# A change to a kernel

A Trainium2 kernel in raw Bass. Each change is traced through the code before it is run; then its result is given, and at the end why.

## The inputs

From the reference program:

~~~python
kernel_name = 'mk_xattn_seq_d2_seqx_r8_09b8d9'
~~~

The reference program's inputs, by name, type and shape:

~~~text
x: float32 [16, 128, 256]
ctx_2048: float32 [16, 128, 256]
L0_xattn_Wq: float32 [128, 128]
L0_xattn_Wk: float32 [128, 128]
L0_xattn_Wv: float32 [128, 128]
L0_xattn_Wo: float32 [128, 128]
L0_xattn_ln_q_g: float32 [128]
L0_xattn_ln_q_b: float32 [128]
L0_xattn_ln_kv_g: float32 [128]
L0_xattn_ln_kv_b: float32 [128]
L0_xattn_ffn_ln_g: float32 [128]
L0_xattn_ffn_ln_b: float32 [128]
L0_xattn_W1: float32 [128, 256]
L0_xattn_b1: float32 [256]
L0_xattn_W2: float32 [256, 128]
L0_xattn_b2: float32 [128]
L1_xattn_ln1_w: float32 [256]
L1_xattn_ln1_b: float32 [256]
L1_xattn_ln2_w: float32 [256]
L1_xattn_ln2_b: float32 [256]
L1_xattn_maa_x: float32 [256]
L1_xattn_maa_w1: float32 [256, 160]
L1_xattn_maa_w2: float32 [5, 32, 256]
L1_xattn_maa_stack: float32 [1, 5, 256]
L1_xattn_time_decay: float32 [256]
L1_xattn_td_w1: float32 [256, 64]
L1_xattn_td_w2: float32 [64, 256]
L1_xattn_u: float32 [32, 8, 1]
L1_xattn_Wr: float32 [256, 256]
L1_xattn_Wk: float32 [256, 256]
L1_xattn_Wv: float32 [256, 256]
L1_xattn_Wg: float32 [256, 256]
L1_xattn_Wo: float32 [256, 256]
L1_xattn_gn_w: float32 [256]
L1_xattn_gn_b: float32 [256]
L1_xattn_ffn_maa_k: float32 [256]
L1_xattn_ffn_maa_r: float32 [256]
L1_xattn_Wfk: float32 [256, 256]
L1_xattn_Wfr: float32 [256, 256]
L1_xattn_Wfv: float32 [256, 256]
~~~

## The kernel

This version passes the check below. Parts that the changes do not touch are left out, as marked.

~~~python
import math
import numpy as np
import concourse.bass as bass
from concourse import mybir
from contextlib import ExitStack
F32 = mybir.dt.float32
BF16 = mybir.dt.bfloat16
ACT = mybir.ActivationFunctionType
ALU = mybir.AluOpType
AX_X = mybir.AxisListType.X
NB, C, T = 16, 128, 256
H0, D0 = 16, 8
# ... lines 13 to 16 left out
ROWS = D0 * NTERM
NTILE = H0 // 2
# ... lines 19 to 24 left out
SLOTS = 4
# ... lines 26 to 28 left out
        self.slot = c % SLOTS
        self.use = it + c // SLOTS
def need(engine, sem, value):
    if isinstance(value, int) and value <= 0:
        return
    engine.wait_ge(sem, value)
def attention(nc, env):
    sb, pb, sem, W = env["sb"], env["pb"], env["sem"], env["in"]
# ... lines 37 to 42 left out
    stats = sb("stats", [128, 4, 6], F32)
    mv = sb("mv", [128, 4, 2], F32)
    rstd = sb("rstd", [128, 4], F32)
    xn = sb("xn", [128, 4, 128], F32)
# ... lines 47 to 49 left out
    KS = [sb(f"KS{s}", [128, NTILE, T], BF16) for s in range(SLOTS)]
    QS = [sb(f"QS{s}", [128, 2, NTILE, T], BF16) for s in range(SLOTS)]
# ... lines 52 to 65 left out
    va_set, stack_set = sem("va_set"), sem("stack_set")
    x_in = [sem(f"x_in{s}") for s in range(SLOTS)]
    pos_added = sem("pos_added")
    tokens_ready = sem("tokens_ready")
    stats_done, aggr_done, var_done = sem("stats_done"), sem("aggr_done"), sem("var_done")
    rstd_ready, normed = sem("rstd_ready"), sem("normed")
    channels_ready, qkvT_ready = sem("channels_ready"), sem("qkvT_ready")
    qk_ready, v_ready = sem("qk_ready"), sem("v_ready")
    part1_done, rest_done, part2_done, part3_done = sem("part1_done"), sem("rest_done"), sem("part2_done"), sem("part3_done")
    va_ready = sem("va_ready")
    q_kept = [sem(f"q_kept{s}") for s in range(SLOTS)]
    stack_out = [sem(f"stack_out{s}") for s in range(SLOTS)]
    stack_in = [sem(f"stack_in{s}") for s in range(SLOTS)]
    m_in = [sem(f"m_in{s}") for s in range(SLOTS)]
    raw_out = [sem(f"raw_out{s}") for s in range(SLOTS)]
    smax_ready, max_done = sem("smax_ready"), sem("max_done")
    mhigh_done, mparts_ready, mT_psum, mT_ready = sem("mhigh_done"), sem("mparts_ready"), sem("mT_psum"), sem("mT_ready")
    scores_ready, exp_done, pv_done, raw_ready = sem("scores_ready"), sem("exp_done"), sem("pv_done"), sem("raw_ready")
# ... lines 84 to 92 left out
    def iterations(engine, run, then={}):
        for v in range(-3, 1 + SLOTS):
            run(plan(0, v, True))
        with engine.Fori(1, NB // SLOTS - 1) as it:
            for c in range(1, 1 + SLOTS):
                run(plan(it, c, False))
        for v in range(NB - SLOTS + 1, NB + 2):
            run(plan(0, v, True))
            if v in then:
                then[v]()
# ... lines 103 to 106 left out
    def tensor(pe):
        def run(p):
            for s in range(UNITS):
# ... lines 110 to 130 left out
                if prev and u % 2 == 1:
                    kb, tp, _ = cunit(u)
# ... lines 133 to 157 left out
                if s == 6 and a_:
                    pe.wait_ge(normed, a_.n + 1)
# ... lines 160 to 175 left out
    def scalar(act):
# ... lines 177 to 180 left out
        def run(p):
            if p["x"]:
# ... lines 183 to 187 left out
                act.dma_start(xin[x.slot][:, :, :], W["x_ctx"][bass.ds(x.n, 1), :, :, :].rearrange("o c w t -> (o c) w t")).then_inc(x_in[x.slot], 16)
# ... lines 189 to 237 left out
    def vector(dve, then):
        def run(p):
            for s in range(UNITS):
# ... lines 241 to 263 left out
                if s == 4 and a:
# ... lines 265 to 268 left out
                    last.then_inc(normed, 1)
                if s == 12 and a:
                    dve.wait_ge(part1_done, a.n + 1)
                    need(dve, part3_done, a.n)
                    nc.vector.tensor_tensor(rest[:, :, :], M0[:, :].rearrange("p (w t) -> p w t", w=2),
                                            parts[a.slot][:, :, 0, :], ALU.subtract).then_inc(rest_done, 1)
                if s == UNITS - 1 and p["b"]:
# ... lines 276 to 280 left out
                    nc.vector.tensor_tensor(mparts[:, :, 1, :], mx[:, :, :], mparts[:, :, 0, :], ALU.subtract).then_inc(mparts_ready, 1)
        iterations(dve, run, then)
    def gpsimd(pool):
        def run(p):
            a, x = p["a"], p["x"]
            if a:
                pool.wait_ge(aggr_done, a.n + 1)
                need(pool, normed, a.n)
                nc.gpsimd.tensor_tensor(rstd[:, :], mv[:, :, 1], epst[:, 0:4], ALU.add).then_inc(var_done, 1)
                pool.wait_ge(var_done, a.n + 1)
                nc.gpsimd.tensor_tensor(rstd[:, :], rstd[:, :], half[:, 0:4], ALU.pow).then_inc(rstd_ready, 1)
            if x:
                pool.wait_ge(x_in[x.slot], x.use * 16 + 16)
# ... lines 294 to 296 left out
                nc.gpsimd.tensor_tensor(xpe[x.slot][:, :, :], xin[x.slot][:, :, :], pe_tab[:, :, :], ALU.add).then_inc(pos_added, 1)
            if a:
                pool.wait_ge(rest_done, a.n + 1)
                part = parts[a.slot]
                nc.gpsimd.tensor_tensor(part[:, :, 1, :], rest[:, :, :], zero[:, :, :].broadcast_to((128, 2, T)), ALU.add).then_inc(part2_done, 1)
                pool.wait_ge(part2_done, a.n + 1)
                nc.gpsimd.tensor_tensor(part[:, :, 2, :], rest[:, :, :], part[:, :, 1, :], ALU.subtract).then_inc(part3_done, 1)
# ... lines 304 to 308 left out
    def tables(sp):
        sp.dma_start(pe_tab[:, :, :], W["pos"].unsqueeze(1).broadcast_to((128, 2, T))).then_inc(consts_in, 16)
        for dst, src in ((wq, "L0_xattn_Wq"), (wk, "L0_xattn_Wk"), (wv, "L0_xattn_Wv")):
            sp.dma_start(dst[:, :], W[src]).then_inc(consts_in, 16)
        sp.dma_start(lnc[:, :], W["ln"]).then_inc(consts_in, 16)
    def sync(sp, then):
        def run(p):
# ... lines 316 to 318 left out
            if l:
# ... lines 320 to 323 left out
                for w in range(2):
                    view = scr["stack"][l.slot, w].rearrange("(hh t d) m q -> hh (d m) t q", hh=2, d=D0)
                    for hh in range(2):
                        rows = slice(64 * hh, 64 * hh + ROWS)
                        dst = KS[l.slot][rows, :, :] if w else QS[l.slot][rows, hh, :, :]
                        sp.dma_start(dst, view[hh]).then_inc(stack_in[l.slot], 16)
# ... lines 330 to 332 left out
            if a:
# ... lines 334 to 337 left out
                dst, part = scr["stack"][a.slot], parts[a.slot]
                for w, m, n, p0 in ((0, 0, 3, 0), (0, 3, 2, 1), (0, 5, 1, 2), (1, 0, 3, None), (1, 3, 2, None), (1, 5, 1, None)):
                    src = part[:, w, 0:n, :] if p0 is None else part[:, w, p0:p0 + 1, :].broadcast_to((128, n, T))
                    sp.dma_start(dst[w, :, m:m + n, :], src).then_inc(stack_out[a.slot], 16)
# ... lines 342 to 351 left out
FP = 2
NPAIR = NB // FP
# ... lines 354 to 358 left out
        self.slot = c % 2
        self.use = it + c // 2
def feed_forward(nc, env):
    sb, pb, sem, W, scr = env["sb"], env["pb"], env["sem"], env["in"], env["dram"]
    ident, half, epst = env["ident"], env["half"], env["epst"]
    wo, w1, w2, fvec = env["f_wo"], env["f_w1"], env["f_w2"], env["f_vec"]
    keep = env["keep"]
# ... lines 366 to 370 left out
    xn = sb("f_xn", [128, 4, 128], F32)
# ... lines 372 to 376 left out
    stats, mv, rstd = sb("f_stats", [128, 4, 6], F32), sb("f_mv", [128, 4, 2], F32), sb("f_rstd", [128, 4], F32)
    first = sb("f_first", [128, 1], F32)
# ... lines 379 to 381 left out
    den_in, den_done, den_out = sem("den_in"), sem("den_done"), sem("den_out")
    f_in = [sem(f"f_in{s}") for s in range(2)]
    f_kept = [sem(f"f_kept{s}") for s in range(2)]
    f_ctx, f_y, f_r, f_tok = sem("f_ctx_ready"), sem("f_y_ready"), sem("f_r_ready"), sem("f_tokens_ready")
    f_stats, f_aggr, f_var, f_rstd = sem("f_stats_done"), sem("f_aggr_done"), sem("f_var_done"), sem("f_rstd_ready")
    f_normed, f_chan, f_h = sem("f_normed"), sem("f_channels_ready"), sem("f_h_ready")
    f_hid, f_ge, f_ff, f_out, f_rk = sem("f_hidden_ready"), sem("f_gelu_ready"), sem("f_ff_ready"), sem("f_out_ready"), sem("f_r_biased")
    IN = 6 * 16
    def plan(it, c, static):
        def pair(off):
            return Pair(it, c + off) if not static or 0 <= c + off < NPAIR else None
        return pair(1), pair(0), pair(-1), pair(-2)
    def iterations(engine, run, then):
        for v in (0, 1):
            run(*plan(0, v, True))
            for step in then.get(v, ()):
                step()
        with engine.Fori(1, NPAIR // 2 - 1) as it:
            for c in (0, 1):
                run(*plan(it, c, False))
        for v in range(NPAIR - 2, NPAIR + 2):
            run(*plan(0, v, True))
            for step in then.get(v, ()):
                step()
# ... lines 406 to 447 left out
    def gpsimd(pool, then):
        def context(a):
            pool.wait_ge(f_in[a.slot], a.use * IN + IN)
            need(pool, f_y, a.n - 1)
            nc.gpsimd.tensor_tensor(cn[a.slot][:, :], ctx_t[a.slot][:, :, :].rearrange("p b q -> p (b q)"),
                                    rden[a.slot][:, :, :].rearrange("p b q -> p (b q)"), ALU.mult).then_inc(f_ctx, 1)
        def run(nxt, a, b, c):
            if nxt:
                context(nxt)
            if a:
                pool.wait_ge(f_aggr, a.n + 1)
                nc.gpsimd.tensor_tensor(rstd[:, :], mv[:, :, 1], epst[:, 0:4], ALU.add).then_inc(f_var, 1)
                pool.wait_ge(f_var, a.n + 1)
                nc.gpsimd.tensor_tensor(rstd[:, :], rstd[:, :], half[:, 0:4], ALU.pow).then_inc(f_rstd, 1)
        context(Pair(0, 0))
        iterations(pool, run, then)
    def tensor(pe, then):
        def run(nxt, a, b, c):
# ... lines 466 to 494 left out
    def scalar(act, then):
        def run(nxt, a, b, c):
# ... lines 497 to 513 left out
    def vector(dve, then):
        def run(nxt, a, b, c):
            if a:
                dve.wait_ge(f_y, a.n + 1)
                nc.vector.tensor_tensor(r[a.slot][:, :], Y[:, :], q_t[a.slot][:, :, :].rearrange("p b q -> p (b q)"), ALU.add).then_inc(f_r, 1)
# ... lines 519 to 529 left out
            if c:
# ... lines 531 to 533 left out
                nc.vector.tensor_tensor(o[c.slot][:, :, :].rearrange("p b q -> p (b q)"), O[:, :], rk[c.slot][:, :], ALU.add).then_inc(f_out, 1)
            if a:
                need(dve, f_out, a.n - 1)
                dve.wait_ge(f_r, a.n + 1)
                nc.vector.tensor_scalar(rk[a.slot][:, :], r[a.slot][:, :], fvec[:, 2:3], None, ALU.add).then_inc(f_rk, 1)
                dve.wait_ge(f_rstd, a.n + 1)
                need(dve, f_chan, a.n)
                for j in range(4):
                    last = nc.vector.tensor_scalar(xn[:, j, :], t1[a.slot][:, j, :], mv[:, j, 0:1], rstd[:, j:j + 1], ALU.subtract, ALU.mult)
                last.then_inc(f_normed, 1)
        iterations(dve, run, {1: [lambda: invert(dve, 1)], **then})
    return {"tensor": tensor, "scalar": scalar, "vector": vector, "gpsimd": gpsimd, "sync": sync,
            "early_denominators": early_denominators, "early_pairs": early_pairs, "invert": invert, "kept": kept}
L1, E1, H1, S1 = 128, 256, 32, 8
EB = E1 // 128
GB = 2
NG = NB // GB
NMIX, DM, DD = 5, 32, 64
JH = 4
VECS = ("ln1_w", "ln1_b", "maa_x", "stack0", "stack1", "stack2", "stack3", "stack4", "time_decay", "u", "gn_w", "gn_b",
        "ln2_w", "ln2_b", "ffn_maa_k", "ffn_maa_r")
MIX_K, MIX_W, MIX_V, MIX_R, MIX_G = range(NMIX)
MIX_ORDER = (MIX_W, MIX_K, MIX_V, MIX_R, MIX_G)
def early_tiles(keep):
    N = GB * L1
    x_in = [keep(f"g_xin{i}", [128, GB, E1], F32) for i in range(2)]
# ... lines 560 to 569 stand in the diff
    w, vec, hvec = env["g_w"], env["g_vec"], env["g_hvec"]
    maa1, maa2, maa2b, td1, td2 = env["g_maa1"], env["g_maa2"], env["g_maa2b"], env["g_td1"], env["g_td2"]
    headsum, centre, headmean, hsel = env["g_headsum"], env["g_centre"], env["g_headmean"], env["g_hsel"]
    N = GB * L1
    def v(name, eb):
        return vec[:, eb, VECS.index(name):VECS.index(name) + 1]
    def t3(name):
        return sb(name, [128, EB, N], F32)
    def two(name):
        return [t3(f"{name}{i}") for i in range(2)]
    def bl(ap):
# ... lines 581 to 587 stand in the diff
    tdh = sb("g_tdh", [DD, N], F32)
    ew = t3("g_ew")
    wS, kT, vT, rT = two("g_wS"), two("g_k"), two("g_v"), two("g_r")
    s0 = [sb(f"g_s0_{i}", [128, EB, S1, GB], F32) for i in range(2)]
    UN = [(hb, jq) for jq in range(S1 // JH) for hb in range(EB)]
    NU = len(UN)
    vbc = [sb(f"g_vbc{i}", [128, JH, N], F32) for i in range(NU)]
    aS = [sb(f"g_a{i}", [128, JH, N], F32) for i in range(2)]
    SS = [sb(f"g_S{i}", [128, JH, N], F32) for i in range(2)]
    gth, ruk = t3("g_gth"), t3("g_ruk")
    gs, og = two("g_gs"), two("g_og")
    xres = [sb(f"g_xres{i}", [128, GB, E1], F32) for i in range(2)]
    st0 = [sb(f"g_st0_{i}", [128, EB, GB], F32) for i in range(2)]
# ... lines 601 to 608 stand in the diff
        return bank[:, :].rearrange("p (a n) -> p a n", a=EB)
    FEAT, MIX, PROJ_A, PROJ_B, STATE, T6, T7 = pb[0], pb[1:3], pb[3], pb[4], pb[5], pb[6], pb[7]
    def feat(g):
        return T7 if isinstance(g.n, int) and g.n == 0 else FEAT
    NM = NMIX * EB
    def mix_bank(g, i):
        return pair(MIX[((g.slot * NM + i) // EB) % 2])[:, i % EB, :]
    def mix_buffer(g, i):
        return z[(g.slot * NM + i) % NZ][:, :]
    decay_set = sem("g_decay_set")
# ... lines 619 to 627 stand in the diff
    def plan(it, c, static):
        def group(off):
            return Pair(it, c + off) if not static or 0 <= c + off < NG else None
        return group(2), group(1) if not (static and c == -1) else None, group(0), group(-1), group(-2)
    def iterations(engine, run):
        for c in range(-1, 4):
            run(*plan(0, c, True))
        with engine.Fori(2, NG // 2 - 1) as it:
            for c in (0, 1):
                run(*plan(it, c, False))
        for c in range(NG - 2, NG + 2):
            run(*plan(0, c, True))
    first = Pair(0, 0)
    def sync(sp, kept):
        def x_rows(g):
            return scr["x1"][bass.ds(g.n * GB, GB), :, :].rearrange("b l e -> l b e")
        def small(name, g):
            return W[name][bass.ds(g.n, 1), :, :].rearrange("o p x -> (o p) x")
        def load_front(g):
            src, src_st = x_rows(g), small("st1", g)
            need(sp, s["edge"], g.n - 1)
            need(sp, s["normed"], g.n - 1)
            sp.dma_start(x_in[g.slot][:, :, :], src).then_inc(x_ready[g.slot], 16)
            sp.dma_start(st1[g.slot][:, :, :].rearrange("p a b -> p (a b)"), src_st).then_inc(x_ready[g.slot], 16)
        def run(x, e, f, m, t):
            if m:
                src, src_st = x_rows(m), small("st0", m)
                need(sp, s["edgec"], m.n - 1)
# ... lines 656 to 660 left out
            if f:
# ... lines 662 to 664 left out
                sp.wait_ge(s["evac"], f.n * PJ + J_V + 1)
# ... lines 666 to 668 left out
                for i, (hb, jq) in enumerate(UN):
                    need(sp, s["kv"], f.n * NU - NU + i + 1)
                    src = scr["v"][f.slot, 16 * hb:16 * hb + 16, jq].rearrange("h j n -> h (j n)")
                    sp.dma_start(vbc[i][:, :, :].rearrange("p j n -> p (j n)"), src.unsqueeze(1).broadcast_to((16, S1, JH * N))).then_inc(g_vin[i], 16)
            if t:
                dst = W["out"][bass.ds(t.n * GB, GB), :, :].rearrange("b l e -> l b e")
                sp.wait_ge(s["fin"], t.n + 1)
                sp.dma_start(dst, out_t[t.slot][:, :, :]).then_inc(g_out[t.slot], 16)
        kept(sp, 1)
        load_front(Pair(0, 0))
        kept(sp, NPAIR)
        iterations(sp, run)
        for i in range(2):
            sp.wait_ge(g_out[i], NG // 2 * 16)
    def gpsimd(pool):
        def rsqrt(n, i, aggr, var, done):
            _, mv, rstd = norms[i]
            pool.wait_ge(s[aggr], n + 1)
            nc.gpsimd.tensor_tensor(rstd[:, :], mv[:, :, 1], epst[:, 0:GB], ALU.add).then_inc(s[var], 1)
            pool.wait_ge(s[var], n + 1)
            nc.gpsimd.tensor_tensor(rstd[:, :], rstd[:, :], half[:, 0:GB], ALU.pow).then_inc(s[done], 1)
        def shift(n, src, dst, ready, edge, done):
            pool.wait_ge(s[ready], n + 1)
            pool.wait_ge(s[edge], n + 1)
            for eb in range(EB):
                last = nc.gpsimd.tensor_tensor(bl(dst[:, eb, :]), src[:, eb, :, 0:L1], src[:, eb, :, 1:L1 + 1], ALU.subtract)
            last.then_inc(s[done], 1)
        def scale(e):
# ... lines 697 to 703 stand in the diff
                if not f:
                    return
                for i in range(i0, i1):
                    mix, eb = MIX_ORDER[i // EB], i % EB
                    pool.wait_ge(s["z"], f.n * NM + i + 1)
                    nc.gpsimd.tensor_tensor(bl(xm[mix][f.slot][:, eb, :]), bl(mix_buffer(f, i)), xa[f.slot][:, eb, :, 1:L1 + 1], ALU.add).then_inc(s["xm"], 1)
            def key_value(i):
                if not m:
                    return
                hb = UN[i][0]
                if i == 0:
                    pool.wait_ge(s["evac"], m.n * PJ + J_K + 1)
                pool.wait_ge(g_vin[i], m.n * 16 + 16)
                need(pool, s["summed"], m.n * NU + i - 1)
                key = bl(kT[m.slot][:, hb, :])[:, :, 0:L1 - 1].unsqueeze(1).broadcast_to((128, JH, GB, L1 - 1))
                a4 = aS[i % 2][:, :, :].rearrange("p j (b l) -> p j b l", b=GB)
                v4 = vbc[i][:, :, :].rearrange("p j (b l) -> p j b l", b=GB)
                nc.gpsimd.tensor_tensor(a4[:, :, :, 1:L1], v4[:, :, :, 0:L1 - 1], key, ALU.mult).then_inc(s["kv"], 1)
            key_value(0)
            if f:
                need(pool, s["proj"], f.n * PJ)
                need(pool, s["projg"], f.n - 1)
            mixed(0, 4)
            key_value(1)
            if t:
                pool.wait_ge(s["on2"], t.n + 1)
                pool.wait_ge(s["gsd"], t.n * EB + EB)
                need(pool, s["wo"], t.n)
                nc.gpsimd.tensor_tensor(gated[:, :, :], on[:, :, :], gs[t.slot][:, :, :], ALU.mult).then_inc(s["gated"], 1)
            if e:
                scale(e)
            mixed(4, 6)
            key_value(2)
            if t:
                rsqrt(t.n, 1, "aggr2", "var3", "rstd2")
# ... lines 739 to 747 stand in the diff
    def tensor(pe):
        def to_features(src, bank, ready, n, done):
            pe.wait_ge(s[ready], n + 1)
            for eb in range(EB):
                for b in range(GB):
                    last = nc.tensor.transpose(bank[:, eb * N + b * L1:eb * N + (b + 1) * L1], src[:, b, eb * 128:(eb + 1) * 128], ident[:, :])
            last.then_inc(s[done], 1)
# ... lines 755 to 766 stand in the diff
                i0 = MIX_ORDER.index(mix) * EB
                need(pe, s["z"], f.n * NM + i0 - EB)
                for i in range(i0, i0 + EB):
                    eb = i - i0
                    if mix == 4:
                        last = nc.tensor.matmul(mix_bank(f, i), maa2b[:, eb * 128:(eb + 1) * 128], th5b[:, :], start=True, stop=True)
                    else:
                        r = slice(DM * mix, DM * mix + DM)
                        last = nc.tensor.matmul(mix_bank(f, i), maa2[r, eb * 128:(eb + 1) * 128], th5[r, :], start=True, stop=True, tile_position=(DM * mix, 0))
                last.then_inc(s["xxx"], 1)
            def project(g, mix, wt, bank, done):
                pe.wait_ge(s["xm"], g.n * NM + (MIX_ORDER.index(mix) + 1) * EB)
                for ob in range(EB):
                    for eb in range(EB):
                        last = nc.tensor.matmul(pair(bank)[:, ob, :], wt[:, eb, ob * 128:(ob + 1) * 128], xm[mix][g.slot][:, eb, :],
                                                start=(eb == 0), stop=(eb == EB - 1))
                last.then_inc(s[done], 1)
            def sums(i):
# ... lines 785 to 789 left out
                pe.wait_ge(s["rs"], m.n * NU + i + 1)
                for j in range(JH):
                    last = nc.tensor.matmul(pair(STATE)[H1 * j:H1 * j + H1, jq, :], headsum[:, hb, 0:H1], aS[i % 2][:, j, :],
                                            start=(hb == 0), stop=(hb == EB - 1))
                last.then_inc(s["summed"], 1)
            def to_positions(src, wt, bank, done):
                for b in range(GB):
                    for eb in range(EB):
                        last = nc.tensor.matmul(bank[:, b * E1:(b + 1) * E1], src[:, eb, b * L1:(b + 1) * L1], wt[:, eb, :],
                                                start=(eb == 0), stop=(eb == EB - 1))
                last.then_inc(s[done], 1)
# ... lines 801 to 807 left out
            if f:
                pe.wait_ge(s["th5"], f.n + 1)
# ... lines 810 to 819 left out
            if m:
                pe.wait_ge(s["ruk"], m.n + 1)
# ... lines 822 to 824 left out
                last.then_inc(s["cb"], 1)
                pe.wait_ge(s["evac"], m.n * PJ + J_V + 1)
                project(m, MIX_G, w["Wg"], PROJ_B, "projg")
            if f:
                mixes(MIX_V)
                pe.wait_ge(s["xm"], f.n * NM + EB)
# ... lines 831 to 833 left out
                last.then_inc(s["proj"], 1)
# ... lines 835 to 840 left out
            if t:
                pe.wait_ge(s["rgtc"], t.n + 1)
                nc.tensor.matmul(T6[:, 0:N], hsel[:, :], rgT[:, :], start=True, stop=True).then_inc(s["rb"], 1)
            if f:
                pe.wait_ge(s["evac"], f.n * PJ + J_HID + 1)
                need(pe, s["gsd"], f.n * EB)
                for ob in range(EB):
                    last = nc.tensor.matmul(pair(PROJ_B)[:, ob, :], td2[:, ob * 128:(ob + 1) * 128], tdh[:, :], start=True, stop=True)
                last.then_inc(s["proj"], 1)
                project(f, MIX_K, w["Wk"], PROJ_A, "proj")
            if f:
                mixes(MIX_R)
            if t:
                pe.wait_ge(s["gated"], t.n + 1)
                to_positions(gated, w["Wo"], T7, "wo")
            sums(1)
            if f:
                pe.wait_ge(s["evac"], f.n * PJ + J_DECAY + 1)
                project(f, MIX_V, w["Wv"], PROJ_B, "proj")
                mixes(MIX_G)
            if e:
                features(e)
            if t:
                to_features(xn2, T6, "normed2", t.n, "feat2")
            if f:
                pe.wait_ge(s["evac"], f.n * PJ + J_K + 1)
                project(f, MIX_R, w["Wr"], PROJ_A, "proj")
            sums(2)
# ... lines 869 to 881 stand in the diff
                to_positions(kk, w["Wfv"], T7, "fvp")
        return {NPAIR: [lambda: features(first)], NPAIR + 1: [lambda: mixing(first)]}, lambda: iterations(pe, run)
# ... lines 884 to 890 stand in the diff
                last = nc.scalar.activation(xa[e.slot][:, eb, :, 1:L1 + 1], bl(pair(feat(e))[:, eb, :]), ACT.Identity, bias=v("ln1_b", eb), scale=v("ln1_w", eb))
            last.then_inc(s["xa"], 1)
        def mixing_tanh(e):
            need(act, s["xxx"], e.n * NMIX)
            act.wait_ge(s["maa"], e.n + 1)
            nc.scalar.activation(th5b[:, :], feat(e)[0:DM, N:2 * N], ACT.Tanh)
            nc.scalar.activation(th5[:, :], feat(e)[:, 0:N], ACT.Tanh).then_inc(s["th5"], 1)
        def run(x, e, f, m, t):
            def ready(j):
                act.wait_ge(s["proj"], f.n * PJ + j + 1)
            if t:
                act.wait_ge(s["cent"], t.n + 1)
                need(act, s["var2"], t.n)
                nc.scalar.activation(cols(sq), T6[:, :], ACT.Square)
                need(act, s["on"], t.n)
                nc.scalar.activation(cols(cent), T6[:, :], ACT.Copy).then_inc(s["sq"], 1)
                need(act, s["vg"], t.n)
                act.wait_ge(s["var2"], t.n + 1)
                nc.scalar.activation(sd[:, :], T7[:, 0:GB * H1], ACT.Sqrt, bias=epst[:, 0:1]).then_inc(s["sd"], 1)
            if m:
                need(act, s["gsd"], m.n * EB)
                act.wait_ge(s["projg"], m.n + 1)
                nc.scalar.activation(cols(gth), PROJ_B[:, :], ACT.Tanh, scale=0.5).then_inc(s["gth"], 1)
            if t:
                need(act, s["rb"], t.n)
                act.wait_ge(s["rgt"], t.n + 1)
                nc.scalar.activation(rgT[:, :], T7[0:H1, N:2 * N], ACT.Copy).then_inc(s["rgtc"], 1)
            if f:
                ready(J_HID)
                nc.scalar.activation(tdh[:, :], PROJ_A[0:DD, 0:N], ACT.Tanh).then_inc(s["evac"], 1)
# ... lines 921 to 925 left out
            if f:
                ready(J_DECAY)
                for eb in range(EB):
                    last = nc.scalar.activation(ew[:, eb, :], pair(PROJ_B)[:, eb, :], ACT.Exp, bias=v("time_decay", eb))
                last.then_inc(s["evac"], 1)
                if isinstance(f.n, int) and f.n == 0:
                    act.wait_ge(decay_set, 1)
                need(act, s["scan"], f.n * NU - NU)
                act.wait_ge(s["evac"], f.n * PJ + J_DECAY + 1)
                for eb in range(EB):
                    last = nc.scalar.activation(bl(wS[f.slot][:, eb, :])[:, :, 1:L1], bl(ew[:, eb, :])[:, :, 0:L1 - 1], ACT.Exp, scale=-1.0)
                last.then_inc(s["ewd"], 1)
                need(act, s["kv"], f.n * NU - NU)
                need(act, s["ruk"], f.n - 1)
                ready(J_K)
                nc.scalar.activation(cols(kT[f.slot]), PROJ_A[:, :], ACT.Copy).then_inc(s["evac"], 1)
                need(act, g_vout[f.slot], f.use * 16 * JH)
                need(act, s["cv"], f.n - 1)
                ready(J_V)
                nc.scalar.activation(cols(vT[f.slot]), PROJ_B[:, :], ACT.Copy).then_inc(s["evac"], 1)
# ... lines 946 to 952 stand in the diff
                last.then_inc(s["xc"], 1)
            if f:
                need(act, s["rs"], f.n * NU - NU)
                ready(J_R)
                nc.scalar.activation(cols(rT[f.slot]), PROJ_A[:, :], ACT.Copy).then_inc(s["evac"], 1)
            if e:
                mixing_tanh(e)
            if t:
                need(act, s["fvp"], t.n)
                act.wait_ge(s["kkp"], t.n + 1)
                nc.scalar.activation(cols(kk), T7[:, :], ACT.Relu).then_inc(s["kkr"], 1)
                act.wait_ge(s["kkr"], t.n + 1)
                nc.scalar.activation(cols(kk), cols(kk), ACT.Square).then_inc(s["kk"], 1)
                need(act, s["y"], t.n)
                act.wait_ge(s["rrp"], t.n + 1)
                nc.scalar.activation(cols(th2), T6[:, :], ACT.Tanh, scale=0.5).then_inc(s["th2"], 1)
        return {NPAIR: [lambda: affine(first)], NPAIR + 1: [lambda: mixing_tanh(first)]}, lambda: iterations(act, run)
    def vector(dve, kept):
        def statistics(n, i, src, st_, edge, ag):
            stats, mv, _ = norms[i]
            for b in range(GB):
                last = nc.vector.bn_stats(stats[:, b, :], src[:, b, :])
            last.then_inc(s[st_], 1)
            dve.wait_ge(s[st_], n + 1)
            edge()
            for b in range(GB):
                last = nc.vector.bn_aggr(mv[:, b, :], stats[:, b, :])
            last.then_inc(s[ag], 1)
        def normalise(n, i, src, dst, ready, done):
            _, mv, rstd = norms[i]
            dve.wait_ge(s[ready], n + 1)
            for b in range(GB):
                last = nc.vector.tensor_scalar(dst[:, b, :], src[:, b, :], mv[:, b, 0:1], rstd[:, b:b + 1], ALU.subtract, ALU.mult)
            last.then_inc(s[done], 1)
        def first_statistics(e):
# ... lines 988 to 1005 stand in the diff
                    return
                for i in range(i0, i1):
                    kind, eb = MIX_ORDER[i // EB], i % EB
                    need(dve, s["xm"], f.n * NM + i - NZ + 1)
                    if eb == 0:
                        dve.wait_ge(s["xxx"], f.n * NMIX + i // EB + 1)
                    nc.vector.scalar_tensor_tensor(mix_buffer(f, i), mix_bank(f, i), v(f"stack{kind}", eb), sx[f.slot][:, eb, :], ALU.add, ALU.mult).then_inc(s["z"], 1)
            def scan(i):
                if not m:
                    return
                hb, jq = UN[i]
                if i == 0:
                    dve.wait_ge(s0_ready[m.slot], m.use * 16 + 16)
                    dve.wait_ge(s["ewd"], m.n + 1)
                dve.wait_ge(s["kv"], m.n * NU + i + 1)
                a4 = aS[i % 2][:, :, :].rearrange("p j (b l) -> p j b l", b=GB)
                nc.vector.tensor_copy(a4[:, :, :, 0], s0[m.slot][:, hb, jq * JH:(jq + 1) * JH, :]).then_inc(s["edge2"], 1)
                dve.wait_ge(s["edge2"], m.n * NU + i + 1)
                for j in range(JH):
                    last = nc.vector.tensor_tensor_scan(SS[i % 2][:, j, :], wS[m.slot][:, hb, :], aS[i % 2][:, j, :], 0.0, ALU.mult, ALU.add)
                last.then_inc(s["scan"], 1)
                dve.wait_ge(s["scan"], m.n * NU + i + 1)
                nc.vector.tensor_tensor(aS[i % 2][:, :, :], SS[i % 2][:, :, :], rT[m.slot][:, hb:hb + 1, :].broadcast_to((128, JH, N)), ALU.mult).then_inc(s["rs"], 1)
            if m:
                need(dve, s["cb"], m.n)
                dve.wait_ge(s["evac"], m.n * PJ + J_R + 1)
                for hb in range(EB):
                    last = nc.vector.scalar_tensor_tensor(ruk[:, hb, :], rT[m.slot][:, hb, :], v("u", hb), kT[m.slot][:, hb, :], ALU.mult, ALU.mult)
                last.then_inc(s["ruk"], 1)
            if isinstance(f, Pair) and isinstance(f.n, int) and f.n == 0:
                kept(dve, NPAIR)
                for i in range(2):
                    last = nc.vector.memset(wS[i][:, :, :].rearrange("p a (b l) -> p a b l", b=GB)[:, :, :, 0], 0.0)
                last.then_inc(decay_set, 1)
            mix(0, 4)
            if m:
                need(dve, s["cent"], m.n - 1)
                dve.wait_ge(s["cb"], m.n + 1)
                nc.vector.tensor_tensor(og[m.slot][:, :, :], STATE[:, 0:N].unsqueeze(1).broadcast_to((128, EB, N)), vT[m.slot][:, :, :], ALU.mult).then_inc(s["cv"], 1)
# ... lines 1045 to 1048 left out
            scan(0)
            if m:
                need(dve, s["gated"], m.n - 1)
                dve.wait_ge(s["gth"], m.n + 1)
                nc.vector.scalar_tensor_tensor(cols(gs[m.slot]), cols(gth), 1.0, PROJ_B[:, :], ALU.add, ALU.mult).then_inc(s["gsd"], EB)
            mix(4, 6)
            if t:
                need(dve, s["gated"], t.n)
                dve.wait_ge(s["sq"], t.n + 1)
                dve.wait_ge(s["rb"], t.n + 1)
                nc.vector.tensor_tensor(on[:, :, :], cent[:, :, :], T6[:, 0:N].unsqueeze(1).broadcast_to((128, EB, N)), ALU.mult).then_inc(s["on"], 1)
            if e:
                first_statistics(e)
            scan(1)
            mix(6, 8)
            if t:
                dve.wait_ge(res_ready[t.slot], t.use * 32 + 32)
                dve.wait_ge(s["wo"], t.n + 1)
# ... lines 1067 to 1073 stand in the diff
                first_norm(e)
            if t:
# ... lines 1076 to 1091 stand in the diff
                nc.vector.tensor_tensor(cols(og[m.slot]), STATE[:, :], cols(og[m.slot]), ALU.add).then_inc(s["og"], 1)
            mix(8, 10)
            if t:
                dve.wait_ge(s["th2"], t.n + 1)
                dve.wait_ge(s["fvp"], t.n + 1)
                nc.vector.scalar_tensor_tensor(cols(y), cols(th2), 1.0, T7[:, :], ALU.add, ALU.mult).then_inc(s["y"], 1)
# ... lines 1098 to 1105 stand in the diff
    with persistent:
        sem = lambda name: persistent.enter_context(nc.semaphore(name))
        sb = lambda name, shape, dt: persistent.enter_context(nc.sbuf_tensor(name, shape, dt))
        env = {"sem": sem, "in": W, "sb": sb}
        env["pb"] = [persistent.enter_context(nc.psum_tensor(f"bank{i}", [128, 512], F32)) for i in range(8)]
        env["dram"] = {
            "stack": nc.dram_tensor("stack_scratch", [SLOTS, 2, 128, NTERM, T], BF16).ap(),
            "q": nc.dram_tensor("q_scratch", [NB, C, T], F32).ap(),
            "raw": nc.dram_tensor("raw_scratch", [NB, 128, 4, T], F32).ap(),
            "rden": nc.dram_tensor("rden_scratch", [NB, 4, D0, 4, T], F32).ap(),
            "x1": nc.dram_tensor("x1_scratch", [NB, C, T], F32).ap(),
            "v": nc.dram_tensor("v_scratch", [2, H1, S1 // JH, JH, GB * L1], F32).ap(),
# ... lines 1118 to 1121 left out
        env.update(ident=ident, ident_b=ident_b, half=half, epst=epst, zero=zero)
        shapes = {
            "f_wo": [128, C], "f_w1": [128, 2 * C], "f_w2": [128, F0, C], "f_vec": [128, 3 + F0],
            "g_vec": [128, EB, len(VECS)], "g_maa1": [128, EB, NMIX * DM], "g_maa2": [128, E1], "g_maa2b": [DM, E1],
            "g_td1": [128, EB, DD], "g_td2": [DD, E1], "g_headsum": [128, EB, 128], "g_centre": [128, 2, 128],
            "g_headmean": [128, H1], "g_hsel": [H1, 128],
        }
        for name, shape in shapes.items():
# ... lines 1130 to 1138 stand in the diff
        phases = []
        for phase in (attention, feed_forward, recurrent):
            with ExitStack() as arena:
                env["sb"] = lambda name, shape, dt: arena.enter_context(nc.sbuf_tensor(name, shape, dt))
                phases.append(phase(nc, env))
        block = persistent.enter_context(nc.Block())
        @block.sync
        def _(sp):
            sp.dma_start(ident[:, :], W["ident"]).then_inc(consts_in, 16)
            phases[0]["tables"](sp)
            for tile, src in loads:
                sp.dma_start(tile[tuple(slice(None) for _ in tile.shape)], src).then_inc(weights_in, 16)
# ... lines 1151 to 1157 left out
        def _(pool):
# ... lines 1159 to 1161 left out
            pool.wait_ge(const_set, 3)
            phases[0]["gpsimd"](pool)
            first_group, rest = phases[2]["gpsimd"](pool)
            phases[1]["gpsimd"](pool, first_group)
            rest()
        @block.tensor
        def _(pe):
            pe.wait_ge(consts_in, env["nconst"])
# ... lines 1170 to 1175 stand in the diff
        @block.scalar
        def _(act):
            phases[0]["scalar"](act)
            act.wait_ge(weights_in, 16 * len(loads))
            act.wait_ge(hvec_set, 1)
            first_group, rest = phases[2]["scalar"](act)
            phases[1]["scalar"](act, first_group)
            rest()
        @block.vector
        def _(dve):
            phases[0]["clear"](dve)
            dve.wait_ge(consts_in, env["nconst"])
            nc.vector.tensor_copy(ident_b[:, :], ident[:, :]).then_inc(ident_cast, 1)
            phases[0]["vector"](dve, {NB - 1: lambda: phases[1]["invert"](dve, 0)})
# ... lines 1190 to 1195 stand in the diff
MATS = ("Wk", "Wv", "Wr", "Wg", "Wo", "Wfk", "Wfr", "Wfv")
def arrays_for(inputs):
    a = {k: np.asarray(v) for k, v in inputs.items()}
    p0, p1 = "L0_xattn_", "L1_xattn_"
    out = {k: a[k] for k in (p0 + "Wq", p0 + "Wk", p0 + "Wv")}
    out["ln"] = np.stack([a[p0 + k] for k in ("ln_q_g", "ln_q_b", "ln_kv_g", "ln_kv_b")], axis=1)
    x, ctx = a["x"], a["ctx_2048"]
    out["x_ctx"] = np.stack([x, ctx], axis=2)
# ... lines 1204 to 1209 left out
    rows = [(2 * g + j % 2 + NTILE * (j // 2)) * D0 + d for j in range(4) for d in range(D0) for g in range(4)]
    out["f_wo"] = a[p0 + "Wo"][rows]
# ... lines 1212 to 1216 left out
    by_j = np.arange(E1).reshape(H1, S1).T.reshape(-1)
    vecs = {n: a[p1 + n] for n in VECS if p1 + n in a}
    vecs.update({n: a[p1 + n][by_j] for n in ("gn_w", "gn_b")})
    vecs["u"] = a[p1 + "u"].reshape(E1)
    vecs.update({f"stack{f}": a[p1 + "maa_stack"][0, f] for f in range(NMIX)})
    out["g_vec"] = halves(np.stack([vecs[n] for n in VECS], axis=1))
# ... lines 1223 to 1239 left out
def kernel(**inputs):
# ... lines 1241 to 1244 left out
    W = {k[3:]: nc.dram_tensor(k, v.shape, mybir.dt.from_np(v.dtype), kind="ExternalInput").ap() for k, v in arrays.items()}
    W["out"] = nc.dram_tensor("result", (NB, L1, E1), F32, kind="ExternalOutput").ap()
# ... lines 1247 to 1249 left out
~~~

## The check

Each version is built for the chip and then run in the instruction-level simulator with its race detector on. The run must end, and the outputs must be finite and agree with the reference within bounds. A version can fail by a data race, a semaphore race, a deadlock, NaN or inf, wrong values, a read of memory that it has not written, or a refusal by the build. The simulator fills memory that was never written with NaN and refuses most reads of bytes that still belong to an earlier tile.

## Change 1, to the kernel above

~~~diff
--- before.py
+++ after.py
@@ -560,10 +560,9 @@
     st1 = [keep(f"g_st1_{i}", [128, EB, GB], F32) for i in range(2)]
     xn, sx = keep("g_xn", [128, GB, E1], F32), [keep(f"g_sx{i}", [128, EB, N], F32) for i in range(2)]
     xa = [keep(f"g_xa_{i}", [128, EB, GB, L1 + 1], F32) for i in range(2)]
-    mixin = keep("g_mixin", [128, EB, N], F32)
     th5, th5b = keep("g_th5", [128, N], F32), keep("g_th5b", [DM, N], F32)
     norms = [(keep(f"g_stats{i}", [128, GB, 6], F32), keep(f"g_mv{i}", [128, GB, 2], F32), keep(f"g_rstd{i}", [128, GB], F32)) for i in range(2)]
-    return x_in, st1, xn, sx, xa, mixin, th5, th5b, norms
+    return x_in, st1, xn, sx, xa, th5, th5b, norms
 def recurrent(nc, env):
     sb, pb, sem, W, scr = env["sb"], env["pb"], env["sem"], env["in"], env["dram"]
     ident, half, epst = env["ident"], env["half"], env["epst"]
@@ -581,7 +580,8 @@
         return ap.rearrange("p (b l) -> p b l", b=GB)
     def cols(tile):
         return tile[:, :, :].rearrange("p a n -> p (a n)")
-    x_in, st1, xn, sx, xa, mixin, th5, th5b, norms = env["early_tiles"]
+    x_in, st1, xn, sx, xa, th5, th5b, norms = env["early_tiles"]
+    shifted = env["g_shifted"]
     NZ = 4
     z = [sb(f"g_z{i}", [128, N], F32) for i in range(NZ)]
     xm = [two(f"g_xm{f}_") if f == MIX_G else [t3(f"g_xm{f}")] * 2 for f in range(NMIX)]
@@ -601,8 +601,8 @@
     cent, sq, on, gated = t3("g_cent"), t3("g_sq"), t3("g_on"), t3("g_gated")
     sd, rg, rgT = sb("g_sd", [128, GB * H1], F32), sb("g_rg", [128, GB, H1], F32), sb("g_rgT", [H1, N], F32)
     x1 = sb("g_x1", [128, GB, E1], F32)
-    xn2, xa2, sx2 = sb("g_xn2", [128, GB, E1], F32), sb("g_xa2", [128, EB, GB, L1 + 1], F32), t3("g_sx2t")
-    xk, xr, kk = t3("g_xk"), t3("g_xr"), t3("g_kk")
+    xn2, xa2 = sb("g_xn2", [128, GB, E1], F32), sb("g_xa2", [128, EB, GB, L1 + 1], F32)
+    kk = t3("g_kk")
     th2, y = sb("g_th2", [128, GB, E1], F32), sb("g_y", [128, GB, E1], F32)
     out_t = [sb(f"g_out{i}", [128, GB, E1], F32) for i in range(2)]
     def pair(bank):
@@ -619,9 +619,9 @@
     x_ready, res_ready, s0_ready = ([sem(f"g_{k}{i}") for i in range(2)] for k in ("x_ready", "res_ready", "s0_ready"))
     g_out, g_vout = [sem(f"g_out{i}") for i in range(2)], [sem(f"g_vout{i}") for i in range(2)]
     g_vin = [sem(f"g_vin{i}") for i in range(NU)]
-    names = ("stats aggr var rstd normed feat xa edge sx mixin maa th5 xxx z xm proj evac projg gth gsd ewd kv edge2 scan rs summed ruk cb "
+    names = ("stats aggr var rstd normed feat xa edge sx maa th5 xxx z xm proj evac projg gth gsd ewd kv edge2 scan rs summed ruk cb "
              "cv og cent sq var2 sd vg rgt rgtc rb on on2 gated wo x1 "
-             "stats2 aggr2 var3 rstd2 normed2 feat2 xc edgec sx2 xk kkp kkr kk rrp th2 fvp y fin").split()
+             "stats2 aggr2 var3 rstd2 normed2 feat2 xc edgec kkp kkr kk rrp th2 fvp y fin").split()
     s = {n: sem("g_" + n) for n in names}
     PJ = 5
     J_HID, J_DECAY, J_K, J_V, J_R = range(PJ)
@@ -697,7 +697,6 @@
             rsqrt(e.n, 0, "aggr", "var", "rstd")
         def difference(e):
             need(pool, s["z"], e.n * NM - NM)
-            need(pool, s["mixin"], e.n - 1)
             shift(e.n, xa[e.slot], sx[e.slot], "xa", "edge", "sx")
         def run(x, e, f, m, t):
             def mixed(i0, i1):
@@ -739,9 +738,6 @@
             mixed(6, 8)
             if e:
                 difference(e)
-            if t:
-                need(pool, s["xk"], t.n)
-                shift(t.n, xa2, sx2, "xc", "edgec", "sx2")
             key_value(3)
             mixed(8, 10)
         return {NPAIR - 1: [lambda: scale(first)], NPAIR + 1: [lambda: difference(first)]}, lambda: iterations(pool, run)
@@ -755,12 +751,16 @@
         def features(e):
             need(pe, s["th5"], e.n)
             to_features(xn, feat(e), "normed", e.n, "feat")
+        def shifts(name):
+            own, before = shifted[name]
+            return [(wt, eb, l0) for eb in range(EB) for wt, l0 in ((own, 1), (before, 0))]
         def mixing(e):
-            pe.wait_ge(s["mixin"], e.n + 1)
-            for eb in range(EB):
-                nc.tensor.matmul(feat(e)[:, 0:N], maa1[:, eb, 0:128], mixin[:, eb, :], start=(eb == 0), stop=(eb == EB - 1))
-            for eb in range(EB):
-                last = nc.tensor.matmul(feat(e)[0:DM, N:2 * N], maa1[:, eb, 128:160], mixin[:, eb, :], start=(eb == 0), stop=(eb == EB - 1))
+            pe.wait_ge(s["xa"], e.n + 1)
+            pe.wait_ge(s["edge"], e.n + 1)
+            for c0, c1, rows, n0 in ((0, 128, 128, 0), (128, 160, DM, N)):
+                for k, (wt, eb, l0) in enumerate(shifts("maa")):
+                    last = nc.tensor.matmul(feat(e)[0:rows, n0:n0 + N], wt[:, eb, c0:c1], xa[e.slot][:, eb, :, l0:l0 + L1],
+                                            start=(k == 0), stop=(k == 2 * EB - 1))
             last.then_inc(s["maa"], 1)
         def run(x, e, f, m, t):
             def mixes(mix):
@@ -869,13 +869,18 @@
             if e:
                 mixing(e)
             if t:
-                pe.wait_ge(s["xk"], t.n + 1)
+                pe.wait_ge(s["xc"], t.n + 1)
+                pe.wait_ge(s["edgec"], t.n + 1)
                 for ob in range(EB):
-                    for eb in range(EB):
-                        last = nc.tensor.matmul(pair(T7)[:, ob, :], w["Wfk"][:, eb, ob * 128:(ob + 1) * 128], xk[:, eb, :],
-                                                start=(eb == 0), stop=(eb == EB - 1))
+                    for k, (wt, eb, l0) in enumerate(shifts("Wfk")):
+                        last = nc.tensor.matmul(pair(T7)[:, ob, :], wt[:, eb, ob * 128:(ob + 1) * 128], xa2[:, eb, :, l0:l0 + L1],
+                                                start=(k == 0), stop=(k == 2 * EB - 1))
                 last.then_inc(s["kkp"], 1)
-                to_positions(xr, w["Wfr"], T6, "rrp")
+                for b in range(GB):
+                    for k, (wt, eb, l0) in enumerate(shifts("Wfr")):
+                        last = nc.tensor.matmul(T6[:, b * E1:(b + 1) * E1], xa2[:, eb, b, l0:l0 + L1], wt[:, eb, :],
+                                                start=(k == 0), stop=(k == 2 * EB - 1))
+                last.then_inc(s["rrp"], 1)
             sums(3)
             if t:
                 pe.wait_ge(s["kk"], t.n + 1)
@@ -884,7 +889,7 @@
     def scalar(act):
         def affine(e):
             need(act, s["sx"], e.n - 1)
-            need(act, s["mixin"], e.n - 1)
+            need(act, s["maa"], e.n - 1)
             need(act, s["xm"], e.n * NM - NM)
             act.wait_ge(s["feat"], e.n + 1)
             for eb in range(EB):
@@ -946,7 +951,7 @@
             if e:
                 affine(e)
             if t:
-                need(act, s["xk"], t.n)
+                need(act, s["rrp"], t.n)
                 act.wait_ge(s["feat2"], t.n + 1)
                 for eb in range(EB):
                     last = nc.scalar.activation(xa2[:, eb, :, 1:L1 + 1], bl(pair(T6)[:, eb, :]), ACT.Identity, bias=v("ln2_b", eb), scale=v("ln2_w", eb))
@@ -988,18 +993,12 @@
             dve.wait_ge(x_ready[e.slot], e.use * 32 + 32)
             def edge():
                 need(dve, s["sx"], e.n - 1)
+                need(dve, s["maa"], e.n - 1)
                 nc.vector.tensor_copy(xa[e.slot][:, :, :, 0], st1[e.slot][:, :, :]).then_inc(s["edge"], 1)
             statistics(e.n, 0, x_in[e.slot], "stats", edge, "aggr")
         def first_norm(e):
             need(dve, s["feat"], e.n)
             normalise(e.n, 0, x_in[e.slot], xn, "rstd", "normed")
-        def mixing_input(e):
-            need(dve, s["maa"], e.n)
-            dve.wait_ge(s["xa"], e.n + 1)
-            dve.wait_ge(s["sx"], e.n + 1)
-            for eb in range(EB):
-                last = nc.vector.scalar_tensor_tensor(bl(mixin[:, eb, :]), bl(sx[e.slot][:, eb, :]), v("maa_x", eb), xa[e.slot][:, eb, :, 1:L1 + 1], ALU.mult, ALU.add)
-            last.then_inc(s["mixin"], 1)
         def run(x, e, f, m, t):
             def mix(i0, i1):
                 if not f:
@@ -1067,7 +1066,7 @@
                 nc.vector.tensor_tensor(cols(x1), T7[:, :], cols(xres[t.slot]), ALU.add).then_inc(s["x1"], 1)
                 dve.wait_ge(s["x1"], t.n + 1)
                 def edge():
-                    need(dve, s["sx2"], t.n)
+                    need(dve, s["rrp"], t.n)
                     nc.vector.tensor_copy(xa2[:, :, :, 0], st0[t.slot][:, :, :]).then_inc(s["edgec"], 1)
                 statistics(t.n, 1, x1, "stats2", edge, "aggr2")
             if e:
@@ -1076,16 +1075,6 @@
                 need(dve, s["feat2"], t.n)
                 normalise(t.n, 1, x1, xn2, "rstd2", "normed2")
             scan(2)
-            if e:
-                mixing_input(e)
-            if t:
-                need(dve, s["rrp"], t.n)
-                dve.wait_ge(s["xc"], t.n + 1)
-                dve.wait_ge(s["sx2"], t.n + 1)
-                for dst, name in ((xk, "ffn_maa_k"), (xr, "ffn_maa_r")):
-                    for eb in range(EB):
-                        last = nc.vector.scalar_tensor_tensor(bl(dst[:, eb, :]), bl(sx2[:, eb, :]), v(name, eb), xa2[:, eb, :, 1:L1 + 1], ALU.mult, ALU.add)
-                last.then_inc(s["xk"], 1)
             scan(3)
             if m:
                 dve.wait_ge(s["summed"], m.n * NU + NU)
@@ -1098,8 +1087,7 @@
                 need(dve, g_out[t.slot], t.use * 16)
                 dve.wait_ge(s["y"], t.n + 1)
                 nc.vector.scalar_tensor_tensor(cols(out_t[t.slot]), cols(y), 0.5, cols(x1), ALU.mult, ALU.add).then_inc(s["fin"], 1)
-        return {NPAIR - 1: [lambda: first_statistics(first)], NPAIR: [lambda: first_norm(first)],
-                NPAIR + 1: [lambda: mixing_input(first)]}, lambda: iterations(dve, run)
+        return {NPAIR - 1: [lambda: first_statistics(first)], NPAIR: [lambda: first_norm(first)]}, lambda: iterations(dve, run)
     return {"tensor": tensor, "scalar": scalar, "vector": vector, "gpsimd": gpsimd, "sync": sync}
 def program(nc, W):
     persistent = ExitStack()
@@ -1130,9 +1118,12 @@
             env[name] = sb(name, shape, F32)
         env["g_w"] = {name: sb("g_" + name, [128, EB, E1], F32) for name in MATS}
         env["g_hvec"] = sb("g_hvec", [128, EB, 2], F32)
+        SHIFTS = (("maa", "maa_x", env["g_maa1"], NMIX * DM), ("Wfk", "ffn_maa_k", env["g_w"]["Wfk"], E1), ("Wfr", "ffn_maa_r", env["g_w"]["Wfr"], E1))
+        env["g_shifted"] = {name: (sb("g_own_" + name, [128, EB, n], F32), sb("g_before_" + name, [128, EB, n], F32)) for name, _, _, n in SHIFTS}
         loads = [(env[name], W[name]) for name in shapes] + [(env["g_w"][name], W["g_" + name]) for name in MATS]
         weights_in, consts_in, const_set, hvec_set = sem("weights_in"), sem("consts_in"), sem("const_set"), sem("hvec_set")
         ident_cast = sem("ident_cast")
+        shift_scaled, shift_set = sem("shift_scaled"), sem("shift_set")
         env.update(consts_in=consts_in, const_set=const_set, nconst=16 * 6)
         env["keep"] = sb
         env["early_tiles"] = early_tiles(sb)
@@ -1170,6 +1161,7 @@
             pe.wait_ge(ident_cast, 1)
             phases[0]["tensor"](pe)
             pe.wait_ge(weights_in, 16 * len(loads))
+            pe.wait_ge(shift_set, len(SHIFTS))
             first_group, rest = phases[2]["tensor"](pe)
             phases[1]["tensor"](pe, first_group)
             rest()
@@ -1190,6 +1182,14 @@
             dve.wait_ge(weights_in, 16 * len(loads))
             i = VECS.index("gn_w")
             nc.vector.tensor_scalar(env["g_hvec"][:, :, :], env["g_vec"][:, :, i:i + 2], 0.5, None, ALU.mult).then_inc(hvec_set, 1)
+            for k, (name, mix, wt, _) in enumerate(SHIFTS):
+                own, before = env["g_shifted"][name]
+                i = VECS.index(mix)
+                for eb in range(EB):
+                    last = nc.vector.tensor_scalar(before[:, eb, :], wt[:, eb, :], env["g_vec"][:, eb, i:i + 1], None, ALU.mult)
+                last.then_inc(shift_scaled, 1)
+                dve.wait_ge(shift_scaled, k + 1)
+                nc.vector.tensor_tensor(own[:, :, :], wt[:, :, :], before[:, :, :], ALU.subtract).then_inc(shift_set, 1)
             first_group, rest = phases[2]["vector"](dve, phases[1]["kept"])
             phases[1]["vector"](dve, first_group)
             rest()
~~~

### Trace

**Step 1. Inventory, in diff order.**
- `early_tiles` and its unpacking: `mixin` (2048 B per partition) goes; `shifted = env["g_shifted"]` is added.
- Recurrent tiles: `sx2`, `xk` and `xr` go (6144 B); `xa2` and `kk` stay.
- Names: semaphores `mixin`, `sx2` and `xk` go.
- gpsimd: `difference` loses its `mixin` need, and the second shift (writer of `sx2`) goes.
- tensor: `mixing` reads `xa[e.slot]` at offsets 1 and 0 and waits `xa` and `edge`. The T7 and T6 products read `xa2` and wait `xc` and `edgec`.
- scalar: `affine` needs `maa`; the `xa2` writer needs `rrp`.
- vector: both `edge` functions change needs; `mixing_input` and the `xk`/`xr` block go, also from the early steps.
- program: six persistent tiles, semaphores `shift_scaled` and `shift_set`, DVE code that fills the tiles, and a PE wait for 3.

**Step 2. Algebra.** The old input was `sx*maa + cur` with `sx = prev - cur`, which is prev·maa + cur·(1−maa). The new `before = wt*maa` pairs with l0=0, and `own = wt - before` with l0=1. The scalar `env["g_vec"][:, eb, i:i+1]` lies along the contracted feature, as `v(name, eb)` did. `enumerate(shifts(...))` gives k=0..3; start is at 0 and stop at `2*EB-1` = 3. The sums agree apart from fp32 rounding.

**Step 3. New operands.** The moving operand `xa[...][:, eb, :, l0:l0+128]` is [128, 2, 128] with row pitch 129; 256 columns go to a 256-column output. It starts 4 bytes into a row when l0=1, a legal fp32 address. The output is 2-D while the operand is 3-D; the Trainium skill does not say whether the builder wants equal ranks, so only the element count can be confirmed. The stationary slice `xa2[:, eb, b, l0:l0+L1]` is [128, 128]. Each output stays within one 2 KiB bank. In `mixing` the group over columns 0:256 ends before the second starts, so the second start flag cuts no open sum.

**Step 4. Space.** Persistent growth is 2·(1280+2048+2048) = 10752 B less 2048, so 8704 B during attention and feed-forward. During the recurrent phase it is 2560 B. The printed recurrent arena comes to about 109 KiB and its persistent tiles to about 55 KiB, under roughly 208 KiB. The attention total cannot be formed because lines are left out.

**Step 5. Setup of the shifted weights.** DVE waits `weights_in`, writes both halves of `before`, waits `shift_scaled` at k+1, then writes `own`. PE waits `shift_set` for 3, on top of its weights wait, before any `mixing`. Could DVE need PE past that wait? DVE stands after its attention loop and `invert(dve, 0)`, the same place from which `hvec_set` is raised for ACT. No printed line makes a cycle.

**Step 6. Reuse of `xa`.** Its slot is rewritten two groups later. Column 0 had as readers the difference and now the matmul; the edge needs `sx` and `maa` at e.n−1, which means group e.n−2 is finished. Columns 1.. are also read by the pool's `mixed`; `affine` needs `xm` at (e.n−1)·10. For e=2 these are sx 1, maa 1 and xm 10, all group 0 complete.

**Step 7. Reuse of `xa2` and banks T6, T7.** `rrp` is raised after both products, so `need(..., s["rrp"], t.n)` protects the single `xa2` from ACT and DVE. T7 held the Wo result, read into `x1`; DVE waits `x1` before it raises `edgec`, and PE waits `edgec`. T6 held features read by ACT, and PE waits `xc`. These close.

**Step 8. Waits that left with `mixing_input`.** It held `need maa`, `wait xa`, and `dve.wait_ge(s["sx"], e.n + 1)`. Does DVE still read `sx`? Yes: `mix` reads `sx[f.slot][:, eb, :]` in its `scalar_tensor_tensor`. Which wait now covers the pool's write in `shift(e.n, xa[e.slot], sx[e.slot], ...)`?
- The remaining `sx` need is in `edge`, at e.n−1, which covers group e.n−2 only.
- `mix` waits `xxx`, raised by PE `mixes` after `th5`, raised by ACT after `maa`, raised by PE `mixing`. That formerly waited `mixin`, hence `sx`; now it waits only `xa` and `edge`. The chain no longer passes the pool's subtraction.

**Step 9. Group 0 by hand.** The pool runs `difference(first)` as an early step at NPAIR+1. At c=0, f=0, e=1 and m is absent. DVE does `kept(dve, NPAIR)`, the two memsets, then `mix(0, 4)`. For i=0..3 the `xm` need is i−3, at most 0, so it is skipped. The waits are xxx ≥ 1 and xxx ≥ 2. With m absent, no `kv` wait has occurred. `kept` names the feed-forward output store, which precedes the pool's subtraction rather than following it. Nothing printed orders DVE's read of `sx[0]` after the pool's write; left-out PE lines 810 to 819 could hold a wait, but they are unchanged and nothing there is assumed.

**Step 10. Group 1 and later.** At c=1, f=1, i=0 and 1 need xm ≥ 7 and 8, which are group 0's items up to index 7. The pool issues `mixed(6, 8)` before `difference(e)`, so these do not cover `sx[1]`. The `evac` wait for J_R leads through `project` to xm ≥ 8, again short. From c=2 on, `scan(3)` of the previous trip waits for `key_value(3)`, which the pool issues after `difference(e)`; each Q7 core works in order and completion joins all eight, so the middle and last trips are ordered. The hole is at the first two groups.

**Step 11. Could timing hide it?** Pool and the PE→ACT→PE→DVE chain both start from `xa` and `edge`. The pool's two subtractions may well land first, so values may be right, but no semaphore states the order. A detector that follows ordering reports it. An early read of never-written bytes would be the same fault in another guise.

**Step 12. Weighing.** Algebra, banks, `xa` and `xa2` reuse and the setup close. The unordered write of `sx[0]` by GpSimd against DVE's read in `mix(0, 4)` is present on every schedule and met at the first recurrent trip. The open rank question and attention space are lesser risks. The forecast is a data race on `g_sx0`.

Verdict before the run: it fails with a data race (chance of passing: 7 in 100).

### Result

The version failed with a data race.

~~~text
RaceCondition: Single-core race (core 0)
READ(g_sx0) without proper synchronization with prior op WRITE(g_sx0) which is Pool instruction #115, but this READ is only synchronized with Pool instructions through #114.
Prior Instruction I-972 :  PL TensorTensor wait:S[g_edge]>=1 out=[dt.float32@g_sx0_set:[[512, 128], [1, 256]]] in=[dt.float32@g_xa_0_set:[[516, 128], [129, 2], [1, 128]], dt.float32@g_xa_0_set+1:[[516, 128], [129, 2], [1, 128]]] op=AluOpType.subtract 
Current Instruction I-7557 : DVE TensorScalarPtr wait:S[g_xxx]>=1 out=[dt.float32@g_z0_set:[[256, 128], [1, 256]]] in=[dt.float32@bank1_set:[[512, 128], [1, 256]], dt.float32@g_vec_set+4:[[32, 128], [1, 1]], dt.float32@g_sx0_set:[[512, 128], [1, 256]]] op0=AluOpType.add reverse0=False op1=AluOpType.mult reverse1=False apply_transpose=False is_tensor_scalar_addr=False is_scalar_tensor_tensor=True is_tensor_tensor_scan=False negate_second_output=False  update:S[g_z]++1
~~~

## Trying a fix

Steps 8 and 9 found this fault. Pool instruction #115, `g_edge`-gated I-972, is the subtraction into `g_sx0`; I-7557 is the first `scalar_tensor_tensor` of `mix(0, 4)`, covered only through #114. A repair can make DVE wait for the group's `sx` before item 0; the later `mix` calls inherit it.

~~~diff
--- before.py
+++ after.py
@@ -1006,4 +1006,6 @@
                 for i in range(i0, i1):
                     kind, eb = MIX_ORDER[i // EB], i % EB
+                    if i == 0:
+                        dve.wait_ge(s["sx"], f.n + 1)
                     need(dve, s["xm"], f.n * NM + i - NZ + 1)
                     if eb == 0:
~~~

The pool raises `sx` to f.n + 1 in `difference`, issued one trip earlier or as the early step for group 0, so the wait covers both halves. That `difference` needs `z` only through group f.n − 2, so no cycle forms. The next `sx` increment follows the pool's `mixed(0, 4)`, which waits for `z` items after this wait. No space is added. The remaining risk is a second fault, perhaps on a left-out line, hidden by the early stop. Chance of passing: 88 in 100.

The patched version passed the check.

The run confirms that one wait on `sx` closes the reported race; the patched version was not run on a chip. The patch cures the fault and keeps the whole change. From group 2 on the wait restates an order that `scan(3)` already gives. A wait on `sx` in PE's `mixing` would also order the read, through `maa`, `th5` and `xxx`, but would hold those products behind Pool's subtraction.

## Why change 1 failed

The rule comes from the Trainium skill's overview: engines run in parallel and are ordered only through semaphores. Before the change two paths protected the read: `dve.wait_ge(s["sx"], e.n + 1)` in `mixing_input`, and PE's wait for `mixin`, which carried the subtraction into the `xxx` chain.

The same missing edge exists on a chip, where DVE could read unwritten or partly written bytes; whether the timing ever does so was not run.

The trace in hindsight. Step 8 decided it by listing the waits removed with `mixing_input` and finding `mix` still reading `sx`; step 9 placed it at c = 0 with f = 0. Step 8 and the finding of step 9 hold. Recounted: the `xm` needs of i − 3 for group 0, 7 and 8 for group 1, J_R reaching only `xm` ≥ 8, and 10752, 8704 and 2560 bytes.

Step 9 left PE's hidden lines open, and its remark that the store named by `kept` "precedes the pool's subtraction" rested on left-out code; the message shows only that neither gives the order for group 0. The operand ranks of step 3 and the attention space of step 4 are settled by the build. The hole for group 1 in step 10 was never reported on its own, since the failing run stopped at group 0; the wait in the patched version covers it as well.

To carry over. When a change removes a block, list every wait in it and every semaphore it raised, then check each remaining read or write whose order rested on one of them, on that engine or through another, especially in the first trips where `need` values are zero or negative and emit nothing.
